# A change to a kernel

A Trainium2 kernel in raw Bass. Each change is traced through the code before it is run; then its result is given, and at the end why.

## The inputs

The reference program's inputs, by name, type and shape:

~~~text
dense_ctx: float32 [2048, 16]
ids: int32 [2048, 39]
tbl_0: float32 [1000, 64]
tbl_1: float32 [1000, 64]
tbl_2: float32 [12500, 64]
tbl_3: float32 [1250, 64]
tbl_4: float32 [12500, 64]
tbl_5: float32 [125000, 64]
tbl_6: float32 [125000, 64]
tbl_7: float32 [12500, 64]
tbl_8: float32 [12500, 64]
tbl_9: float32 [1000, 64]
tbl_10: float32 [125000, 64]
tbl_11: float32 [1250, 64]
tbl_12: float32 [1250, 64]
tbl_13: float32 [1000, 64]
tbl_14: float32 [1250, 64]
tbl_15: float32 [1250, 64]
tbl_16: float32 [1000, 64]
tbl_17: float32 [1000, 64]
tbl_18: float32 [1250, 64]
tbl_19: float32 [1000, 64]
tbl_20: float32 [1250, 64]
tbl_21: float32 [12500, 64]
tbl_22: float32 [12500, 64]
tbl_23: float32 [1000, 64]
tbl_24: float32 [1000, 64]
tbl_25: float32 [1250, 64]
tbl_26: float32 [1000, 64]
tbl_27: float32 [1250, 64]
tbl_28: float32 [1000, 64]
tbl_29: float32 [12500, 64]
tbl_30: float32 [1250, 64]
tbl_31: float32 [1250, 64]
tbl_32: float32 [1000, 64]
tbl_33: float32 [1000, 64]
tbl_34: float32 [1250, 64]
tbl_35: float32 [1000, 64]
tbl_36: float32 [1000, 64]
tbl_37: float32 [1250, 64]
tbl_38: float32 [1250, 64]
W_top1: float32 [757, 512]
b_top1: float32 [512]
W_top2: float32 [512, 256]
b_top2: float32 [256]
W_top3: float32 [256, 1]
~~~

## The kernel

This version passes the check below. Parts that the changes do not touch are left out, as marked.

~~~python
import numpy as np
import concourse.bass as bass
from concourse import mybir
from contextlib import ExitStack
P = 128
B = 2048
T = B // P
VOCAB = [1000, 1000, 12500, 1250, 12500, 125000, 125000, 12500, 12500, 1000, 125000, 1250, 1250,
         1000, 1250, 1250, 1000, 1000, 1250, 1000, 1250, 12500, 12500, 1000, 1000, 1250, 1000, 1250,
         1000, 12500, 1250, 1250, 1000, 1000, 1250, 1000, 1000, 1250, 1250]
NF = len(VOCAB)
D = 64
ND = NF // 2
NPAIR = NF * ND
NDENSE = 16
K1 = 6
# ... lines 17 to 20 left out
M2 = N2 // P
TT = 2
NB = TT * P
STEPS = T // TT
N_BIG = 1
# ... lines 26 to 33 stand in the diff
BIG_COLS = -(-12500 // BIG_LOW)
def plan():
    big = [f for f in range(NF) if VOCAB[f] > 1250]
    big.sort(key=lambda f: VOCAB[f])
    streamed, gathered = big[:N_BIG], big[N_BIG:]
# ... lines 39 to 50 left out
GATHERED, STREAMED, GROUPS = plan()
NG = len(GATHERED)
NS = len(GROUPS)
NQ = NS + N_BIG
ORDER = GATHERED + [f for group in GROUPS for f, _ in group] + STREAMED
F = NF - NG
KF = 4 * F + 1
SMALL = F - N_BIG
BASE = [sum(len(g) for g in GROUPS[:q]) for q in range(NQ)]
LANES = P // AHEAD
ONE_AT = P - 1
assert N_BIG == 1 and F <= LANES and BASE[NS - 1] + 4 <= LANES
BIG_PIECES = [min(ROWS_PER_PIECE, BIG_COLS - c) for c in range(0, BIG_COLS, ROWS_PER_PIECE)]
CENTRE = (P // 2, BIG_COLS // 2)
def build(nc, ids, dense, tables, small_rows, big_rows, coef, const, w1, w2, b2, w3, out):
# ... lines 66 to 70 left out
    AX = mybir.AxisListType
    with ExitStack() as ctx:
        def sb(name, shape, dt=f32):
            return ctx.enter_context(nc.sbuf_tensor(name, shape, dt))
        def bank(name):
            return ctx.enter_context(nc.psum_tensor(name, [P, 2 * NB], f32))
        def sem(name):
            return ctx.enter_context(nc.semaphore(name))
        ids_sb = sb("ids_sb", [P, T, NF], i32)
        index = sb("index", [P, 2, TT, NG], i32)
        rows = sb("rows", [P, 2, TT, NG * D])
        digits = sb("digits", [P, T, 2 * F], i32)
        feat = sb("feat", [P, T, KF])
        featT = sb("featT", [P, T * P], f32r)
        coef_raw = sb("coef_raw", [P, NQ * 2 * P], mybir.dt.int16)
# ... lines 86 to 92 stand in the diff
        piece = sb("piece", [P, PIECE_SLOTS, ROWS_PER_PIECE * D])
# ... lines 94 to 100 stand in the diff
        z = sb("z", [P, 2, TT, COLS])
        dense_sb = sb("dense_sb", [P, T, NDENSE])
        ident = sb("ident", [P, P])
        w1_raw = sb("w1_raw", [P, K1, N1])
        w2_raw = sb("w2_raw", [P, M1, N2])
        w1_hi, w1_lo = sb("w1_hi", [P, K1, N1], f32r), sb("w1_lo", [P, K1, N1], f32r)
        w2_hi, w2_lo = sb("w2_hi", [P, M1, N2], f32r), sb("w2_lo", [P, M1, N2], f32r)
        b2_sb = sb("b2_sb", [P, M2])
        w3_sb = sb("w3_sb", [P, M2])
# ... lines 110 to 112 left out
        y = sb("y", [P, T])
        zt_ps = [bank("zt_ps0"), bank("zt_ps1")]
        h1_ps = [bank("h1_ps0"), bank("h1_ps1")]
        h2_ps = bank("h2_ps")
# ... lines 117 to 130 stand in the diff
        digits_made, feat_made, featT_done, featT_made = (sem("digits_made"), sem("feat_made"),
# ... lines 132 to 138 stand in the diff
                                                    sem("kept_made"))
        looked_done, looked_copied = sem("looked_done"), sem("looked_copied")
        back_done, looked_made = sem("back_done"), sem("looked_made")
        summed, s_doubled, z_made, dense_copied = (sem("summed"), sem("s_doubled"), sem("z_made"),
                                                   sem("dense_copied"))
        w1_hi_made, w2_hi_made, w1_split, w2_split = (sem("w1_hi_made"), sem("w2_hi_made"),
                                                      sem("w1_split"), sem("w2_split"))
# ... lines 146 to 158 stand in the diff
        def _(sp):
# ... lines 160 to 183 stand in the diff
        @block.gpsimd
        def _(pool):
            def gather(g, slot):
                nc.gpsimd.tensor_copy(index[:, slot, :, :],
                                      ids_sb[:, bass.ds(g * TT, TT), 0:NG]).then_inc(index_made, 1)
                pool.wait_ge(index_made, g + 1)
                pool.nop(nofuse=True)
                for t in range(TT):
                    for f in range(NG):
# ... lines 193 to 195 left out
                        ).then_inc(gathered[slot], 16)
            nc.gpsimd.memset(ident[:, :], 0.0).then_inc(ident_zero, 1)
# ... lines 198 to 200 left out
            nc.gpsimd.memset(windows[:, :, :], 0.0).then_inc(windows_zero, 1)
            nc.gpsimd.memset(z[:, :, :, NPAIR + NDENSE:NPAIR + NDENSE + 1], 1.0).then_inc(pad_made, 1)
            nc.gpsimd.memset(z[:, :, :, NPAIR + NDENSE + 1:COLS], 0.0).then_inc(pad_made, 1)
            pool.wait_ge(ids_in, 16)
            gather(0, 0)
            gather(1, 1)
            with pool.Fori(0, (STEPS - 2) // 2) as i:
                for slot in range(2):
                    g = 2 * i + 2 + slot
                    pool.wait_ge(summed, TT * (g - 1))
# ... lines 211 to 217 stand in the diff
                                        ALU.bitwise_and).then_inc(digits_made, 1)
                nc.vector.tensor_scalar(digits[:, :, F + SMALL:2 * F], big, 7, None,
                                        ALU.logical_shift_right).then_inc(digits_made, 1)
                nc.vector.tensor_scalar(digits[:, :, 0:SMALL], small, 5, None,
                                        ALU.logical_shift_right).then_inc(digits_made, 1)
                nc.vector.tensor_scalar(digits[:, :, F:F + SMALL], small, SMALL_LOW - 1, None,
# ... lines 224 to 242 stand in the diff
                to = sums[:, q, col:col + count] if q < NS else table[:, q, col:col + count]
# ... lines 244 to 257 stand in the diff
                if q < NS:
                    dve.wait_ge(table_made, q + 1)
                else:
                    dve.wait_ge(table_zero, 1)
                    dve.wait_ge(piece_summed, summed_by_vector(len(pieces) - 1))
                nc.vector.tensor_copy(table_hi[:, q, :], table[:, q, :]).then_inc(table_hi_made, 1)
            def table_low(q):
                dve.wait_ge(table_hi_made, q + 1)
                nc.vector.tensor_tensor(table_lo[:, q, :], table[:, q, :], table_hi[:, q, :].bitcast(f32),
# ... lines 267 to 273 stand in the diff
                nc.vector.tensor_tensor(kept_parts[:, slot, :, :],
                                        onehot[:, slot, 1:2, :].bitcast(f32).broadcast_to((P, 2, NB)),
                                        sel_ps[:, :].rearrange("p (h b) -> p h b", h=2),
                                        ALU.mult).then_inc(kept_made, 1)
            def row_sums(g, slot, t, uses):
                dve.wait_ge(gathered[slot], TT * NG * 16 * uses)
                nc.vector.tensor_reduce(s[:, bass.ds(g * TT + t, 1), 0:NG],
                                        rows[:, slot, t, :].rearrange("p (o f d) -> p o f d", o=1, d=D),
                                        axis=AX.X, op=ALU.add).then_inc(summed, 1)
            def double(g, looks):
                dve.wait_ge(summed, TT * (g + 1))
                dve.wait_ge(looked_made, TT * looks)
                nc.vector.tensor_copy(s[:, bass.ds(g * TT, TT), NF:NF + ND],
                                      s[:, bass.ds(g * TT, TT), 0:ND]).then_inc(s_doubled, 1)
                dve.wait_ge(s_doubled, g + 1)
            def pairs(g, slot, t):
                window = bass.AP(s, 1, [[T * (NF + ND), P], [NF + ND, T], [1, ND], [1, NF]])
                now = bass.ds(g * TT + t, 1)
                nc.vector.tensor_tensor(
                    z[:, slot, t:t + 1, 0:NPAIR].rearrange("p t (d i) -> p t d i", d=ND),
                    s[:, now, 0:NF].unsqueeze(2).broadcast_to((P, 1, ND, NF)),
                    window[:, now], ALU.mult).then_inc(z_made, 1)
            def zt_low(g, parity, c):
                dve.wait_ge(zt_hi_made, 3 * g + c + 1)
                part = slice(2 * c * NB, 2 * (c + 1) * NB)
                nc.vector.tensor_tensor(zt_lo[:, part], zt_ps[(3 * parity + c) % 2][:, :],
                                        zt_hi[:, part].bitcast(f32), ALU.subtract).then_inc(zt_lo_made, 1)
            def h1_low(g, c):
                dve.wait_ge(h1_hi_made, 2 * g + c + 1)
                part = slice(2 * c * NB, 2 * (c + 1) * NB)
                nc.vector.scalar_tensor_tensor(out=h1_lo[:, part], in0=h1_ps[c][:, :], scalar=0.0,
                                               in1=h1_hi[:, part].bitcast(f32),
                                               op0=ALU.max, op1=ALU.subtract).then_inc(h1_lo_made, 1)
            def step(g, parity, looking, uses, looks):
# ... lines 308 to 333 left out
                if more:
                    zt_low(g + 1, nxt, 1)
                keeps(8, NQ)
                if more:
                    zt_low(g + 1, nxt, 2)
# ... lines 339 to 413 stand in the diff
                nc.scalar.activation(z[:, slot, :, NPAIR:NPAIR + NDENSE], dense_sb[:, bass.ds(g * TT, TT), :],
                                     ACT.Copy).then_inc(dense_copied, 1)
            def zt_high(g, parity, c):
                act.wait_ge(zt_done, 3 * g + c + 1)
                nc.scalar.activation(zt_hi[:, 2 * c * NB:2 * (c + 1) * NB],
                                     zt_ps[(3 * parity + c) % 2][:, :], ACT.Copy).then_inc(zt_hi_made, 1)
# ... lines 420 to 423 left out
            def step(g, parity, looking, more):
                def hots(first, last):
                    if looking:
                        for q in range(first, last):
                            n = AHEAD * NQ + g * NQ + q
                            act.wait_ge(kept_made, n - 1)
                            one_hot(n, a_ps, q % 2)
                hots(0, 3)
                h1_high(g, 0)
                if more:
                    dense_copy(g + 1, 1 - parity)
                hots(3, 7)
                h1_high(g, 1)
                hots(7, 8)
                if more:
                    zt_high(g + 1, 1 - parity, 0)
                    zt_high(g + 1, 1 - parity, 1)
                hots(8, NQ)
# ... lines 442 to 489 stand in the diff
            for g in range(LOOKING, STEPS):
                step(g, g % 2, False, g + 1 < STEPS)
        @block.tensor
        def _(pe):
            def select_inputs(q, g, bank_):
                for side in range(2):
                    last = nc.tensor.matmul(bank_[:, side * NB:(side + 1) * NB], coef_sb[0:KF, q, side, :],
                                            featT[0:KF, bass.ds(g * NB, NB)], start=True, stop=True)
                last.then_inc(a_done, 1)
# ... lines 499 to 505 stand in the diff
                    last = nc.tensor.matmul(sel_ps[:, half * NB:(half + 1) * NB], part[:, q, :],
                                            onehot[:, slot, 0, :], start=True, stop=True)
                last.then_inc(sel_done, 1)
            def window(q, values, lane, lanes):
# ... lines 510 to 528 stand in the diff
                    pe.wait_ge(zt_lo_made, 3 * g + c - 1)
                for k in range(2):
                    for t in range(TT):
                        last = nc.tensor.transpose(
                            zt_ps[(3 * parity + c) % 2][:, (k * TT + t) * P:(k * TT + t + 1) * P],
                            z[:, parity, t, (2 * c + k) * P:(2 * c + k + 1) * P], ident[:, :])
                last.then_inc(zt_done, 1)
            def product(out_ap, lhs, rhs, n_chunks, chunks, m):
                terms = [(0, 0), (0, 1), (1, 0)]
                for k in chunks:
                    for a, b in terms:
                        last = nc.tensor.matmul(out_ap, lhs[a][:, k, m * P:(m + 1) * P],
# ... lines 541 to 544 left out
            def first_layer(m, half):
                last = product(h1_ps[m // 2][:, (m % 2) * NB:(m % 2 + 1) * NB], (w1_hi, w1_lo),
                               (zt_hi, zt_lo), K1, range(3 * half, 3 * half + 3), m)
                if m % 2 and half:
                    last.then_inc(h1_done, 1)
            def second_layer(m, half):
                last = product(h2_ps[:, m * NB:(m + 1) * NB], (w2_hi, w2_lo), (h1_hi, h1_lo), M1,
                               range(2 * half, 2 * half + 2), m)
                if m == M2 - 1 and half:
                    last.then_inc(h2_done, 1)
            def head(g):
                pe.wait_ge(zt_lo_made, 3 * g + 2)
                first_layer(0, 0)
            def step(g, parity, looking, more):
                def look(q):
# ... lines 560 to 562 left out
                    pe.wait_ge(onehot_made, n + 1)
                    if q + 1 < NQ:
                        select_inputs(q + 1, g + AHEAD, a_ps)
                    if q > 0:
# ... lines 567 to 573 stand in the diff
                    select_inputs(0, g + AHEAD, a_ps)
                pe.wait_ge(zt_lo_made, 3 * (g + 1))
                for n in range(1, 2 * M1):
                    first_layer(n // 2, n % 2)
                    look(n - 1)
                if more:
                    pe.wait_ge(z_made, TT * (g + 2))
# ... lines 581 to 593 left out
                if looking:
                    pe.wait_ge(kept_made, AHEAD * NQ + (g + 1) * NQ)
                    collect_parts(NQ - 1, (NQ - 1) % 2).then_inc(looked_done, 1)
                second_layer(1, 1)
# ... lines 598 to 654 stand in the diff
            for g in range(LOOKING, STEPS):
                step(g, g % 2, False, g + 1 < STEPS)
def pair_rows():
    number = {}
# ... lines 659 to 687 left out
def constants():
    blocks = np.zeros((P, NS, 4), np.float32)
# ... lines 690 to 692 left out
    ones4 = np.zeros((P, 4), np.float32)
    for j in range(4):
        ones4[j * SMALL_LOW:(j + 1) * SMALL_LOW, j] = 1
    centre = np.zeros((P, 2 * F), np.float32)
# ... lines 697 to 703 stand in the diff
    nc = bacc.Bacc("TRN2", target_bir_lowering=False, num_devices=1)
    arrays = {}
    def put(name, a):
        a = np.ascontiguousarray(a)
        arrays[f"in_{name}"] = a
        return nc.dram_tensor(f"in_{name}", a.shape, mybir.dt.from_np(a.dtype), kind="ExternalInput").ap()
    w1 = np.asarray(inputs["W_top1"])
    laid = np.zeros((COLS, N1), w1.dtype)
    laid[:NPAIR] = w1[pair_rows()]
    laid[NPAIR:NPAIR + NDENSE] = w1[NPAIR:]
    laid[NPAIR + NDENSE] = np.asarray(inputs["b_top1"])
    small = np.zeros((NS, P, SMALL_LOW * D), np.float32)
    for q, group in enumerate(GROUPS):
# ... lines 717 to 722 stand in the diff
        padded[:VOCAB[f]] = np.asarray(inputs[f"tbl_{f}"])
        big[x] = padded.reshape(BIG_COLS, BIG_LOW, D).transpose(1, 0, 2)
    args = [put("ids", np.asarray(inputs["ids"])[:, ORDER]), put("dense_ctx", inputs["dense_ctx"]),
            [put(f"tbl_{f}", inputs[f"tbl_{f}"]) for f in GATHERED],
# ... lines 727 to 735 left out
~~~

## The check

Each version is built for the chip and then run in the instruction-level simulator with its race detector on. The run must end, and the outputs must be finite and agree with the reference within bounds. A version can fail by a data race, a semaphore race, a deadlock, NaN or inf, wrong values, a read of memory that it has not written, or a refusal by the build. The simulator fills memory that was never written with NaN and refuses most reads of bytes that still belong to an earlier tile.

## Change 1, to the kernel above

~~~diff
--- before.py
+++ after.py
@@ -26,8 +26,13 @@
 AHEAD = 4
 ROWS_PER_PIECE = 32
 PIECE_SLOTS = 4
-ON_SCALAR = (2, 4, 6)
-A_RING = 4
+ON_SCALAR = (8,)
+ROW_TURNS = (14, 15)
+BIG_TURNS = (16, 24, 30, 32)
+ON_TENSOR = (3, 5, 7)
+BIG_AFTER = {4: (0,), 6: (1,), 8: (2, 3)}
+A_RING = 2
+HOT_RING = 4
 SEL_RING = 3
 SMALL_LOW = 32
 BIG_LOW = P
@@ -86,7 +91,8 @@
         coef_sb = sb("coef_sb", [P, NQ, 2, P], f32r)
         const_sb = sb("const_sb", [P, const.shape[1]])
         blocks = const_sb[:, 0:4 * NS].rearrange("p (q j) -> p q j", j=4)
-        centre = const_sb[:, 4 * NS + 5:4 * NS + 5 + 2 * F]
+        halves = const_sb[:, 4 * NS + 5:4 * NS + 7]
+        centre = const_sb[:, 4 * NS + 7:4 * NS + 7 + 2 * F]
         windows = sb("windows", [P, 2, 2 * P + 4])
         windows_r = sb("windows_r", [P, 2, 2 * P + 4], f32r)
         looked_T = sb("looked_T", [P, NB])
@@ -94,7 +100,7 @@
         sums = sb("sums", [P, NS, SMALL_LOW])
         table = sb("table", [P, NQ, P])
         table_hi, table_lo = sb("table_hi", [P, NQ, P], f32r), sb("table_lo", [P, NQ, P], f32r)
-        onehot = sb("onehot", [P, A_RING, 2, NB], f32r)
+        onehot = sb("onehot", [P, HOT_RING, 2, NB], f32r)
         kept = sb("kept", [P, SEL_RING, NB])
         kept_parts = sb("kept_parts", [P, 2, 2, NB], f32r)
         s = sb("s", [P, T, NF + ND])
@@ -117,14 +123,19 @@
         a_ps = bank("a_ps")
         sel_ps = bank("sel_ps")
         s_ps = bank("s_ps")
-        a_banks = [a_ps, zt_ps[0], zt_ps[1], h2_ps]
+        a_banks = [a_ps, h2_ps]
         sel_banks = [sel_ps, h1_ps[0], h1_ps[1]]
         looked_ps = s_ps[:, 0:NB]
+        first_ps = zt_ps[0][0:LANES, 0:NB]
+        back_first = zt_ps[1][:, 0:NB].rearrange("p (t e f) -> p t e f", t=TT, f=LANES)
         back_ps = s_ps[:, NB:2 * NB].rearrange("p (t e f) -> p t e f", t=TT, f=LANES)
-        ids_in, const_in, coef_in = sem("ids_in"), sem("const_in"), sem("coef_in")
+        featT_banks = [zt_ps[0], zt_ps[1], zt_ps[1], zt_ps[1]]
+        row_ps = sel_ps[:, NB:NB + len(ON_TENSOR) * SMALL_LOW]
+        ids_in, const_in = sem("ids_in"), sem("const_in")
+        coef_in = [sem("coef_in0"), sem("coef_in1")]
+        w1_in = [sem("w1_in0"), sem("w1_in1")]
         piece_in = [sem(f"piece_in{n}") for n in range(PIECE_SLOTS)]
-        dense_in, w1_in, w2_in, small_in, y_out = (sem("dense_in"), sem("w1_in"), sem("w2_in"),
-                                                   sem("small_in"), sem("y_out"))
+        dense_in, w2_in, small_in, y_out = sem("dense_in"), sem("w2_in"), sem("small_in"), sem("y_out")
         gathered = [sem("gathered0"), sem("gathered1")]
         ident_zero, ident_made, pad_made, index_made = (sem("ident_zero"), sem("ident_made"),
                                                         sem("pad_made"), sem("index_made"))
@@ -132,7 +143,8 @@
                                                           sem("featT_done"), sem("featT_made"))
         coef_made, table_zero, ones_made = sem("coef_made"), sem("table_zero"), sem("ones_made")
         windows_zero, windows_made = sem("windows_zero"), sem("windows_made")
-        piece_summed, row_summed = sem("piece_summed"), sem("row_summed")
+        piece_summed, row_summed, tensor_summed = (sem("piece_summed"), sem("row_summed"),
+                                                   sem("tensor_summed"))
         table_made, table_hi_made, table_split = (sem("table_made"), sem("table_hi_made"),
                                                   sem("table_split"))
         a_done, onehot_made, sel_done, kept_made = (sem("a_done"), sem("onehot_made"), sem("sel_done"),
@@ -146,13 +158,33 @@
         zt_done, zt_hi_made, zt_lo_made = sem("zt_done"), sem("zt_hi_made"), sem("zt_lo_made")
         h1_done, h1_hi_made, h1_lo_made = sem("h1_done"), sem("h1_hi_made"), sem("h1_lo_made")
         h2_done, h2_made, y_done, y_made = sem("h2_done"), sem("h2_made"), sem("y_done"), sem("y_made")
-        pieces = [(q, 0, SMALL_LOW) for q in range(NS)]
-        for x in range(N_BIG):
-            pieces += [(NS + x, ROWS_PER_PIECE * c, n) for c, n in enumerate(BIG_PIECES)]
+        pieces = []
+        for q in range(NS):
+            pieces.append((q, 0, SMALL_LOW))
+            for c in BIG_AFTER.get(q, ()):
+                pieces.append((NS, ROWS_PER_PIECE * c, BIG_PIECES[c]))
+        assert len(pieces) == NS + len(BIG_PIECES)
+        def piece_of(q, c=0):
+            return [n for n, (of, _, _) in enumerate(pieces) if of == q][c]
         def summed_by_vector(n):
-            return sum(2 if q < NS else 1 for q, _, _ in pieces[:n + 1] if q not in ON_SCALAR)
+            return sum(2 if q < NS else 1 for q, _, _ in pieces[:n + 1] if q not in ON_SCALAR + ON_TENSOR)
         def summed_by_scalar(n):
             return SMALL_LOW * sum(q in ON_SCALAR for q, _, _ in pieces[:n + 1])
+        def summed_by_tensor(n):
+            return sum(q in ON_TENSOR for q, _, _ in pieces[:n + 1])
+        LAST = NQ - 2
+        turns = [(q, e) for q in range(LAST) for e in range(AHEAD)]
+        turns += [(q, 0) for q in (LAST, LAST + 1)]
+        FIRST_DONE = len(turns) - 1
+        turns += [(q, e) for e in range(1, AHEAD) for q in (LAST, LAST + 1)]
+        def first_turn(q):
+            return [of for of, _ in turns].index(q)
+        def share(n, q, total, start, count):
+            turn = n - (first_turn(q) - start)
+            if not 0 <= turn < count:
+                return range(0)
+            return range(total * turn // count, total * (turn + 1) // count)
+        COEF_FIRST = 2 * 2 * P
         LOOKING = STEPS - AHEAD
         block = ctx.enter_context(nc.Block())
         @block.sync
@@ -160,24 +192,31 @@
             sp.dma_start(ids_sb[:, :, :], ids.rearrange("(p t) f -> p t f", t=T)).then_inc(ids_in, 16)
             sp.dma_start(const_sb[:, :], const).then_inc(const_in, 16)
             for n, (q, col, count) in enumerate(pieces):
+                if n == 0:
+                    sp.dma_start(coef_raw[0:KF, 0:COEF_FIRST], coef[:, 0:COEF_FIRST]).then_inc(
+                        coef_in[0], 16)
                 if n == 1:
-                    sp.dma_start(coef_raw[0:KF, :], coef).then_inc(coef_in, 16)
+                    sp.dma_start(coef_raw[0:KF, COEF_FIRST:], coef[:, COEF_FIRST:]).then_inc(
+                        coef_in[1], 16)
                 if n >= PIECE_SLOTS:
                     if pieces[n - PIECE_SLOTS][0] in ON_SCALAR:
                         sp.wait_ge(row_summed, summed_by_scalar(n - PIECE_SLOTS))
+                    elif pieces[n - PIECE_SLOTS][0] in ON_TENSOR:
+                        sp.wait_ge(tensor_summed, summed_by_tensor(n - PIECE_SLOTS))
                     else:
                         sp.wait_ge(piece_summed, summed_by_vector(n - PIECE_SLOTS))
                 src = (small_rows[q] if q < NS
                        else big_rows[q - NS][:, col * D:(col + count) * D])
                 sp.dma_start(piece[:, n % PIECE_SLOTS, 0:count * D], src).then_inc(
                     piece_in[n % PIECE_SLOTS], 16)
-                if n == PIECE_SLOTS:
-                    sp.dma_start(w1_raw[:, :, :], w1.rearrange("(k p) n -> p k n", p=P)).then_inc(w1_in, 16)
-                    sp.dma_start(w2_raw[:, :, :], w2.rearrange("(k p) n -> p k n", p=P)).then_inc(w2_in, 16)
-                    sp.dma_start(dense_sb[:, :, :],
-                                 dense.rearrange("(p t) d -> p t d", t=T)).then_inc(dense_in, 16)
-                    sp.dma_start(b2_sb[:, :], b2).then_inc(small_in, 16)
-                    sp.dma_start(w3_sb[:, :], w3).then_inc(small_in, 16)
+            w1_chunks = w1.rearrange("(k p) n -> p k n", p=P)
+            for half in range(2):
+                part = slice(half * K1 // 2, (half + 1) * K1 // 2)
+                sp.dma_start(w1_raw[:, part, :], w1_chunks[:, part, :]).then_inc(w1_in[half], 16)
+            sp.dma_start(dense_sb[:, :, :], dense.rearrange("(p t) d -> p t d", t=T)).then_inc(dense_in, 16)
+            sp.dma_start(w2_raw[:, :, :], w2.rearrange("(k p) n -> p k n", p=P)).then_inc(w2_in, 16)
+            sp.dma_start(b2_sb[:, :], b2).then_inc(small_in, 16)
+            sp.dma_start(w3_sb[:, :], w3).then_inc(small_in, 16)
             sp.wait_ge(y_made, STEPS)
             sp.dma_start(out.rearrange("(p t) o -> p (t o)", t=T), y[:, :]).then_inc(y_out, 16)
             sp.wait_ge(y_out, 16)
@@ -211,7 +250,7 @@
                     gather(g, slot)
         @block.vector
         def _(dve):
-            def features():
+            def make_digits():
                 dve.wait_ge(ids_in, 16)
                 small, big = ids_sb[:, :, NG:NF - N_BIG], ids_sb[:, :, NF - N_BIG:NF]
                 nc.vector.tensor_scalar(digits[:, :, SMALL:F], big, BIG_LOW - 1, None,
@@ -224,19 +263,14 @@
                                         ALU.bitwise_and).then_inc(digits_made, 1)
                 dve.wait_ge(const_in, 16)
                 dve.wait_ge(digits_made, 4)
-                nc.vector.tensor_tensor(feat[:, :, 0:2 * F], digits[:, :, :],
-                                        centre.unsqueeze(1).broadcast_to((P, T, 2 * F)),
+            def features_of(half):
+                now = slice(half * T // 2, (half + 1) * T // 2)
+                nc.vector.tensor_tensor(feat[:, now, 0:2 * F], digits[:, now, :],
+                                        centre.unsqueeze(1).broadcast_to((P, T // 2, 2 * F)),
                                         ALU.subtract).then_inc(feat_made, 1)
-                dve.wait_ge(feat_made, 2)
-                nc.vector.tensor_tensor(feat[:, :, 2 * F:4 * F], feat[:, :, 0:2 * F], feat[:, :, 0:2 * F],
-                                        ALU.mult).then_inc(feat_made, 1)
-            def parts_of(q):
-                if q in ON_SCALAR:
-                    return []
-                if q < NS:
-                    half = SMALL_LOW // 2
-                    return [(q, 0, half), (q, half, half)]
-                return [(n, col, count) for n, (of, col, count) in enumerate(pieces) if of == q]
+                dve.wait_ge(feat_made, 2 + 2 * half)
+                nc.vector.tensor_tensor(feat[:, now, 2 * F:4 * F], feat[:, now, 0:2 * F],
+                                        feat[:, now, 0:2 * F], ALU.mult).then_inc(feat_made, 1)
             def sum_part(q, n, col, count):
                 dve.wait_ge(piece_in[n % PIECE_SLOTS], 16 * (n // PIECE_SLOTS + 1))
                 at = col if q < NS else 0
@@ -244,14 +278,23 @@
                 nc.vector.tensor_reduce(
                     to, piece[:, n % PIECE_SLOTS, at * D:(at + count) * D].rearrange("p (r d) -> p r d", d=D),
                     axis=AX.X, op=ALU.add).then_inc(piece_summed, 1)
+            def sum_half(q, half):
+                sum_part(q, piece_of(q), half * SMALL_LOW // 2, SMALL_LOW // 2)
+            def sum_big(c):
+                sum_part(NS, piece_of(NS, c), ROWS_PER_PIECE * c, BIG_PIECES[c])
             def place(q):
+                own = sums[:, q, :]
                 if q in ON_SCALAR:
-                    dve.wait_ge(row_summed, summed_by_scalar(q))
+                    dve.wait_ge(row_summed, summed_by_scalar(piece_of(q)))
+                elif q in ON_TENSOR:
+                    dve.wait_ge(tensor_summed, summed_by_tensor(piece_of(q)))
+                    at = ON_TENSOR.index(q) * SMALL_LOW
+                    own = row_ps[:, at:at + SMALL_LOW]
                 else:
-                    dve.wait_ge(piece_summed, summed_by_vector(q))
+                    dve.wait_ge(piece_summed, summed_by_vector(piece_of(q)))
                 nc.vector.tensor_tensor(
                     table[:, q, :].rearrange("p (j c) -> p j c", j=4),
-                    sums[:, q, :].unsqueeze(1).broadcast_to((P, 4, SMALL_LOW)),
+                    own.unsqueeze(1).broadcast_to((P, 4, SMALL_LOW)),
                     blocks[:, q, :].unsqueeze(2).broadcast_to((P, 4, SMALL_LOW)),
                     ALU.mult).then_inc(table_made, 1)
             def table_high(q):
@@ -267,7 +310,7 @@
                                         ALU.subtract).then_inc(table_split, 1)
             def keep(n):
                 dve.wait_ge(sel_done, n + 1)
-                nc.vector.tensor_tensor(kept[:, n % SEL_RING, :], onehot[:, n % A_RING, 1, :].bitcast(f32),
+                nc.vector.tensor_tensor(kept[:, n % SEL_RING, :], onehot[:, n % HOT_RING, 1, :].bitcast(f32),
                                         sel_banks[n % SEL_RING][:, 0:NB], ALU.mult).then_inc(kept_made, 1)
             def keep_parts(n, slot):
                 dve.wait_ge(sel_done, n + 1)
@@ -339,75 +382,101 @@
                 if fetched and not looking:
                     for t in range(TT):
                         row_sums(g + 2, parity, t, uses)
+            def w1_low(half):
+                part = slice(half * K1 // 2, (half + 1) * K1 // 2)
+                dve.wait_ge(w1_hi_made, half + 1)
+                nc.vector.tensor_tensor(w1_lo[:, part, :], w1_raw[:, part, :], w1_hi[:, part, :].bitcast(f32),
+                                        ALU.subtract).then_inc(w1_split, 1)
             nc.vector.memset(feat[:, :, 4 * F:KF], 1.0).then_inc(feat_made, 1)
             nc.vector.memset(table[:, NS:NQ, BIG_COLS:P], 0.0).then_inc(table_zero, 1)
-            features()
+            make_digits()
+            features_of(0)
+            for half in range(2):
+                sum_half(0, half)
+            place(0)
+            table_high(0)
+            table_low(0)
+            features_of(1)
             dve.wait_ge(windows_zero, 1)
             nc.vector.tensor_copy(windows[:, 0, ONE_AT:ONE_AT + 4],
                                   const_sb[:, 4 * NS:4 * NS + 4]).then_inc(ones_made, 1)
             nc.vector.tensor_copy(windows[:, 1, ONE_AT:ONE_AT + 1],
                                   const_sb[:, 4 * NS + 4:4 * NS + 5]).then_inc(ones_made, 1)
-            for part in parts_of(0):
-                sum_part(0, *part)
-            place(0)
-            table_high(0)
-            table_low(0)
-            for q in range(NQ):
+            for n, (q, e) in enumerate(turns[:FIRST_DONE + 1]):
                 ahead = q + 1
-                parts = parts_of(ahead) if ahead < NQ else []
-                for e in range(AHEAD):
-                    if e < len(parts):
-                        sum_part(ahead, *parts[e])
-                    if e == AHEAD - 2 and ahead < NS:
+                if ahead < NS:
+                    if e < 2 and ahead not in ON_SCALAR + ON_TENSOR:
+                        sum_half(ahead, e)
+                    if e == 2:
                         place(ahead)
-                    if e == AHEAD - 1 and ahead < NS:
+                    if e == 3:
                         table_high(ahead)
-                    keep(q * AHEAD + e)
-                if ahead < NQ:
-                    if ahead >= NS:
-                        table_high(ahead)
-                    table_low(ahead)
-                if q in (2, 7):
-                    for t in range(TT):
-                        row_sums(q // 7, q // 7, t, 1)
-                if q == 8:
-                    dve.wait_ge(w1_hi_made, 1)
-                    nc.vector.tensor_tensor(w1_lo[:, :, :], w1_raw[:, :, :], w1_hi[:, :, :].bitcast(f32),
-                                            ALU.subtract).then_inc(w1_split, 1)
-                    dve.wait_ge(w2_hi_made, 1)
-                    nc.vector.tensor_tensor(w2_lo[:, :, :], w2_raw[:, :, :], w2_hi[:, :, :].bitcast(f32),
-                                            ALU.subtract).then_inc(w2_split, 1)
+                        table_low(ahead)
+                if n in BIG_TURNS:
+                    sum_big(BIG_TURNS.index(n))
+                if n == BIG_TURNS[-1]:
+                    table_high(NS)
+                    table_low(NS)
+                if n in ROW_TURNS:
+                    row_sums(0, 0, ROW_TURNS.index(n), 1)
+                keep(n)
+            keep(FIRST_DONE + 1)
+            keep(FIRST_DONE + 2)
+            keep(FIRST_DONE + 3)
             double(0, 1)
+            pairs(0, 0, 0)
+            keep(FIRST_DONE + 4)
+            pairs(0, 0, 1)
+            for n in range(FIRST_DONE + 5, len(turns)):
+                keep(n)
+            w1_low(0)
+            zt_low(0, 0, 0)
+            w1_low(1)
+            zt_low(0, 0, 1)
+            zt_low(0, 0, 2)
+            dve.wait_ge(w2_hi_made, 1)
+            nc.vector.tensor_tensor(w2_lo[:, :, :], w2_raw[:, :, :], w2_hi[:, :, :].bitcast(f32),
+                                    ALU.subtract).then_inc(w2_split, 1)
             for t in range(TT):
-                pairs(0, 0, t)
-            for c in range(3):
-                zt_low(0, 0, c)
+                row_sums(1, 1, t, 1)
             with dve.Fori(0, LOOKING // 2) as i:
                 for j in range(2):
-                    step(2 * i + j, j, True, i + 2, 2 * i + j + 1)
+                    step(2 * i + j, j, True, i + 2, 2 * i + j + 2)
             for g in range(LOOKING, STEPS):
-                step(g, g % 2, False, g // 2 + 2, min(g, LOOKING) + 1)
+                step(g, g % 2, False, g // 2 + 2, min(g, LOOKING) + 2)
         @block.scalar
         def _(act):
             def one_hot(n, bank_, slot):
                 act.wait_ge(a_done, n + 1)
                 nc.scalar.activation(onehot[:, slot, :, :].rearrange("p a b -> p (a b)"), bank_[:, :],
                                      ACT.Relu).then_inc(onehot_made, 1)
-            def copy_looked(lanes, count):
+            def copy_looked(source, lanes, count):
                 act.wait_ge(looked_done, count)
-                nc.scalar.activation(looked_T[0:lanes, :], looked_ps[0:lanes, :], ACT.Copy).then_inc(
-                    looked_copied, 1)
-            def place_looked(g, steps, count):
+                nc.scalar.activation(looked_T[0:lanes, :], source, ACT.Copy).then_inc(looked_copied, 1)
+            def place_looked(g, source, lane, steps, count):
                 act.wait_ge(back_done, count)
                 for t in range(TT):
-                    last = nc.scalar.activation(
+                    nc.scalar.activation(
                         s[:, bass.ds(g * TT, steps * TT), NG:NF].rearrange(
                             "p (e t) f -> p e t f", t=TT)[:, :, t, :],
-                        back_ps[:, t, 0:steps, 0:F], ACT.Copy).then_inc(looked_made, 1)
-            def sum_rows(q, first, last):
-                act.wait_ge(piece_in[q % PIECE_SLOTS], 16 * (q // PIECE_SLOTS + 1))
-                for row in range(first, last):
-                    there = piece[:, q % PIECE_SLOTS, row * D:(row + 1) * D]
+                        source[:, t, lane:lane + steps, 0:F], ACT.Copy).then_inc(looked_made, 1)
+            def w1_high(half):
+                part = slice(half * K1 // 2, (half + 1) * K1 // 2)
+                act.wait_ge(w1_in[half], 16)
+                nc.scalar.activation(w1_hi[:, part, :], w1_raw[:, part, :], ACT.Copy).then_inc(w1_hi_made, 1)
+            def coefs(first, last, half):
+                act.wait_ge(coef_in[half], 16)
+                nc.scalar.activation(coef_sb[0:KF, :, :, :].rearrange("p q a m -> p (q a m)")[:, first:last],
+                                     coef_raw[0:KF, first:last], ACT.Copy).then_inc(coef_made, 1)
+            def feature_copy(c):
+                act.wait_ge(featT_done, c + 1)
+                nc.scalar.activation(featT[0:KF, c * 4 * P:(c + 1) * 4 * P], featT_banks[c][0:KF, :],
+                                     ACT.Copy).then_inc(featT_made, 1)
+            def sum_rows(q, rows_):
+                slot = piece_of(q) % PIECE_SLOTS
+                act.wait_ge(piece_in[slot], 16 * (piece_of(q) // PIECE_SLOTS + 1))
+                for row in rows_:
+                    there = piece[:, slot, row * D:(row + 1) * D]
                     nc.scalar.activation(there, there, ACT.Copy,
                                          accum_out=sums[:, q, row:row + 1]).then_inc(row_summed, 1)
             def dense_copy(g, slot):
@@ -442,48 +511,50 @@
                 if more:
                     zt_high(g + 1, 1 - parity, 2)
                 if looking:
-                    copy_looked(LANES, g + 2)
+                    copy_looked(looked_ps[0:LANES, :], LANES, g + 3)
                 act.wait_ge(h2_done, g + 1)
                 for m in range(M2):
                     nc.scalar.activation(h2[:, m, :], h2_ps[:, m * NB:(m + 1) * NB], ACT.Relu,
                                          bias=b2_sb[:, m:m + 1]).then_inc(h2_made, 1)
                 if looking:
-                    place_looked(g + AHEAD, 1, g + 2)
+                    place_looked(g + AHEAD, back_ps, 0, 1, g + 3)
                 act.wait_ge(y_done, g + 1)
                 nc.scalar.activation(y[:, bass.ds(g * TT, TT)], h2_ps[:, 0:TT], ACT.Copy).then_inc(y_made, 1)
-            act.wait_ge(coef_in, 16)
-            nc.scalar.activation(coef_sb[0:KF, :, :, :].rearrange("p q a m -> p (q a m)"), coef_raw[0:KF, :],
-                                 ACT.Copy).then_inc(coef_made, 1)
-            act.wait_ge(ones_made, 2)
-            nc.scalar.activation(windows_r[:, :, :], windows[:, :, :], ACT.Copy).then_inc(windows_made, 1)
-            for c in range(T // 4):
-                act.wait_ge(featT_done, c + 1)
-                nc.scalar.activation(featT[0:KF, c * 4 * P:(c + 1) * 4 * P], zt_ps[c % 2][0:KF, :],
-                                     ACT.Copy).then_inc(featT_made, 1)
-            for q in range(NQ):
-                if q == 7:
-                    act.wait_ge(w1_in, 16)
-                    nc.scalar.activation(w1_hi[:, :, :], w1_raw[:, :, :], ACT.Copy).then_inc(w1_hi_made, 1)
-                    act.wait_ge(w2_in, 16)
-                    nc.scalar.activation(w2_hi[:, :, :], w2_raw[:, :, :], ACT.Copy).then_inc(w2_hi_made, 1)
-                for e in range(AHEAD):
-                    n = q * AHEAD + e
-                    if n >= A_RING:
-                        act.wait_ge(kept_made, n - A_RING + 1)
-                    one_hot(n, a_banks[n % A_RING], n % A_RING)
-                    for ahead in (1, 2):
-                        if q + ahead in ON_SCALAR:
-                            turn, turns = (2 - ahead) * AHEAD + e, 2 * AHEAD - 2
-                            if turn < turns:
-                                sum_rows(q + ahead, SMALL_LOW * turn // turns,
-                                         SMALL_LOW * (turn + 1) // turns)
-            copy_looked(P, 1)
-            place_looked(0, AHEAD, 1)
+            feature_copy(0)
+            coefs(0, COEF_FIRST, 0)
+            feature_copy(1)
+            for n, (q, e) in enumerate(turns):
+                if n == 1:
+                    coefs(COEF_FIRST, NQ * 2 * P, 1)
+                if n == 2:
+                    act.wait_ge(ones_made, 2)
+                    nc.scalar.activation(windows_r[:, :, :], windows[:, :, :],
+                                         ACT.Copy).then_inc(windows_made, 1)
+                if n == FIRST_DONE + 6:
+                    place_looked(0, back_first, 0, 1, 1)
+                if n >= HOT_RING:
+                    act.wait_ge(kept_made, n - HOT_RING + 1)
+                one_hot(n, a_banks[n % A_RING], n % HOT_RING)
+                if n in (3, 8):
+                    feature_copy(2 if n == 3 else 3)
+                if n == FIRST_DONE + 4:
+                    copy_looked(first_ps, LANES, 1)
+                for summed_group in ON_SCALAR:
+                    rows_ = share(n, summed_group, SMALL_LOW, 10, 8)
+                    if rows_:
+                        sum_rows(summed_group, rows_)
+            copy_looked(looked_ps, P, 2)
+            w1_high(0)
             act.wait_ge(dense_in, 16)
+            dense_copy(0, 0)
+            zt_high(0, 0, 0)
+            w1_high(1)
+            zt_high(0, 0, 1)
+            place_looked(1, back_ps, 1, AHEAD - 1, 2)
+            act.wait_ge(w2_in, 16)
+            nc.scalar.activation(w2_hi[:, :, :], w2_raw[:, :, :], ACT.Copy).then_inc(w2_hi_made, 1)
+            zt_high(0, 0, 2)
             act.wait_ge(small_in, 32)
-            dense_copy(0, 0)
-            for c in range(3):
-                zt_high(0, 0, c)
             with act.Fori(0, LOOKING // 2) as i:
                 for j in range(2):
                     step(2 * i + j, j, True, True)
@@ -499,7 +570,7 @@
             def select(n, q):
                 for half, part in enumerate((table_hi, table_lo)):
                     last = nc.tensor.matmul(sel_banks[n % SEL_RING][:, 0:NB], part[:, q, :],
-                                            onehot[:, n % A_RING, 0, :], start=(half == 0), stop=(half == 1))
+                                            onehot[:, n % HOT_RING, 0, :], start=(half == 0), stop=(half == 1))
                 last.then_inc(sel_done, 1)
             def select_parts(q, slot):
                 for half, part in enumerate((table_hi, table_lo)):
@@ -510,19 +581,41 @@
                 first = ONE_AT - BASE[q] - lane
                 return values[:, int(q >= NS), first:first + lanes]
             def collect(n, q, e):
-                return nc.tensor.matmul(looked_ps, window(q, windows, e * LANES, P),
-                                        kept[:, n % SEL_RING, :], start=(n == 0), stop=(n == AHEAD * NQ - 1))
+                of_first = [n for n, (_, e) in enumerate(turns) if e == 0]
+                of_others = [n for n, (_, e) in enumerate(turns) if e > 0]
+                numbers, to, lane, lanes = ((of_first, first_ps, 0, LANES) if e == 0 else
+                                            (of_others, looked_ps, e * LANES, P))
+                last = nc.tensor.matmul(to, window(q, windows, lane, lanes), kept[:, n % SEL_RING, :],
+                                        start=(n == numbers[0]), stop=(n == numbers[-1]))
+                if n == numbers[-1]:
+                    last.then_inc(looked_done, 1)
+            def sum_rows(q, chunks):
+                slot = piece_of(q) % PIECE_SLOTS
+                pe.wait_ge(piece_in[slot], 16 * (piece_of(q) // PIECE_SLOTS + 1))
+                at = ON_TENSOR.index(q) * SMALL_LOW
+                for c in chunks:
+                    last = nc.tensor.matmul(row_ps[:, at + 2 * c:at + 2 * c + 2],
+                                            piece[:, slot, c * P:(c + 1) * P], halves, start=True, stop=True)
+                if c == SMALL_LOW // 2 - 1:
+                    last.then_inc(tensor_summed, 1)
             def collect_parts(q, slot):
                 for half in range(2):
                     last = nc.tensor.matmul(looked_ps[0:LANES, :], window(q, windows_r, 0, LANES),
                                             kept_parts[:, slot, half, :], start=(q == 0 and half == 0),
                                             stop=(q == NQ - 1 and half == 1))
                 return last
-            def turn_back(count):
+            def turn_back(target, count):
                 pe.wait_ge(looked_copied, count)
                 for t in range(TT):
-                    last = nc.tensor.transpose(s_ps[:, NB + t * P:NB + (t + 1) * P],
+                    last = nc.tensor.transpose(target[:, t, :, :].rearrange("p e f -> p (e f)"),
                                                looked_T[:, t * P:(t + 1) * P], ident[:, :])
+                last.then_inc(back_done, 1)
+            def turn_first():
+                pe.wait_ge(looked_copied, 1)
+                for t in range(TT):
+                    last = nc.tensor.transpose(zt_ps[1][:, t * P:t * P + LANES],
+                                               looked_T[0:LANES, t * P:(t + 1) * P],
+                                               ident[0:LANES, 0:LANES])
                 last.then_inc(back_done, 1)
             def transpose_z(g, parity, c, first=False):
                 if not (first and c < 2):
@@ -567,7 +660,7 @@
                         pe.wait_ge(kept_made, n)
                     select_parts(q, q % 2)
                     if q == 1:
-                        pe.wait_ge(looked_copied, g + 1)
+                        pe.wait_ge(looked_copied, g + 2)
                     if q > 0:
                         collect_parts(q - 1, (q - 1) % 2)
                 if looking:
@@ -598,57 +691,68 @@
                 if more:
                     head(g + 1)
                 if looking:
-                    turn_back(g + 2)
+                    turn_back(back_ps, g + 3)
                 pe.wait_ge(h2_made, M2 * (g + 1))
                 for t in range(TT):
                     for m in range(M2):
                         last = nc.tensor.matmul(h2_ps[:, t:t + 1], h2[:, m, t * P:(t + 1) * P],
                                                 w3_sb[:, m:m + 1], start=(m == 0), stop=(m == M2 - 1))
                 last.then_inc(y_done, 1)
+            def turn_features(c):
+                pe.wait_ge(feat_made, 3 if c < 2 else 5)
+                if c == 3:
+                    pe.wait_ge(featT_made, 3)
+                for t in range(4):
+                    last = nc.tensor.transpose(featT_banks[c][0:KF, t * P:(t + 1) * P],
+                                               feat[:, 4 * c + t, :], ident[:, :])
+                last.then_inc(featT_done, 1)
             pe.wait_ge(ident_made, 1)
-            pe.wait_ge(feat_made, 3)
-            for c in range(T // 4):
-                if c >= 2:
-                    pe.wait_ge(featT_made, c - 1)
-                for t in range(4):
-                    last = nc.tensor.transpose(zt_ps[c % 2][0:KF, t * P:(t + 1) * P], feat[:, 4 * c + t, :],
-                                               ident[:, :])
-                last.then_inc(featT_done, 1)
-            pe.wait_ge(featT_made, T // 4)
+            turn_features(0)
+            turn_features(1)
+            pe.wait_ge(featT_made, 2)
             pe.wait_ge(coef_made, 1)
-            turns = [(q, e) for q in range(NQ) for e in range(AHEAD)]
-            for n in range(A_RING - 1):
+            for n in range(A_RING):
                 select_inputs(*turns[n], a_banks[n])
             for n, (q, e) in enumerate(turns):
-                later = n + A_RING - 1
+                pe.wait_ge(onehot_made, n + 1)
+                later = n + A_RING
                 if later < len(turns):
-                    if n > 0:
-                        pe.wait_ge(onehot_made, n)
+                    if turns[later][0] == 2 and turns[later][1] == 0:
+                        pe.wait_ge(coef_made, 2)
                     select_inputs(*turns[later], a_banks[later % A_RING])
-                pe.wait_ge(onehot_made, n + 1)
+                if n == FIRST_DONE + 4:
+                    turn_first()
                 if n >= SEL_RING:
                     pe.wait_ge(kept_made, n - SEL_RING + 1)
-                if e == 0:
+                if n == first_turn(q):
                     pe.wait_ge(table_split, q + 1)
                 select(n, q)
+                if n in (0, 6):
+                    turn_features(2 if n == 0 else 3)
+                if n == 2:
+                    pe.wait_ge(ones_made, 2)
+                    pe.wait_ge(const_in, 16)
                 if n >= 2:
-                    if n == 2:
-                        pe.wait_ge(windows_made, 1)
                     pe.wait_ge(kept_made, n - 1)
                     collect(n - 2, *turns[n - 2])
+                for summed_group in ON_TENSOR:
+                    chunks = share(n, summed_group, SMALL_LOW // 2, 8, 6)
+                    if chunks:
+                        sum_rows(summed_group, chunks)
             for n in range(len(turns) - 2, len(turns)):
                 pe.wait_ge(kept_made, n + 1)
-                last = collect(n, *turns[n])
-            last.then_inc(looked_done, 1)
-            turn_back(1)
+                collect(n, *turns[n])
             pe.wait_ge(pad_made, 2)
             pe.wait_ge(z_made, TT)
             pe.wait_ge(dense_copied, 1)
-            for c in range(3):
-                transpose_z(0, 0, c, first=True)
-            pe.wait_ge(w1_split, 1)
+            transpose_z(0, 0, 0, first=True)
+            transpose_z(0, 0, 1, first=True)
+            turn_back(back_ps, 2)
+            transpose_z(0, 0, 2, first=True)
+            pe.wait_ge(w1_split, 2)
+            head(0)
+            pe.wait_ge(windows_made, 1)
             pe.wait_ge(w2_split, 1)
-            head(0)
             with pe.Fori(0, LOOKING // 2) as i:
                 for j in range(2):
                     step(2 * i + j, j, True, True)
@@ -697,7 +801,10 @@
     centre[:, SMALL:F] = CENTRE[0]
     centre[:, F + SMALL:] = CENTRE[1]
     one = np.ones((P, 1), np.float32)
-    return np.concatenate([blocks.reshape(P, -1), ones4, one, centre], axis=1)
+    halves = np.zeros((P, 2), np.float32)
+    for h in range(2):
+        halves[h * D:(h + 1) * D, h] = 1
+    return np.concatenate([blocks.reshape(P, -1), ones4, one, halves, centre], axis=1)
 def kernel(**inputs):
     import concourse.bacc as bacc
     from concourse.bass_utils import run_bass_kernel_spmd as run
@@ -717,6 +824,8 @@
         for f, base in group:
             flat = np.asarray(inputs[f"tbl_{f}"]).reshape(-1)
             small[q, base:].reshape(-1)[:flat.size] = flat
+        if q in ON_TENSOR:
+            small[q] = small[q].reshape(P, SMALL_LOW // 2, 2, D).transpose(2, 3, 1, 0).reshape(P, -1)
     big = np.zeros((N_BIG, P, BIG_COLS, D), np.float32)
     for x, f in enumerate(STREAMED):
         padded = np.zeros((BIG_COLS * BIG_LOW, D), np.float32)
~~~

### Trace

1. The hunks, in order:
- Constants: ON_SCALAR (8,), ON_TENSOR (3,5,7), A_RING 2, HOT_RING 4, turn numbers.
- `halves` in const_sb; `centre` moves two columns; `onehot` sized by HOT_RING.
- Banks: a_banks = a_ps, h2_ps; `first_ps` in zt_ps[0]; `back_first` in zt_ps[1]; `featT_banks`; `row_ps` in sel_ps. coef_in and w1_in are split; tensor_summed is new.
- `pieces` interleaved; `turns` reordered.
- Sync: coef and w1 in two parts each, weights after all pieces.
- Vector: features in halves, `place` may read row_ps, new prologue, `looks` + 1.
- Scalar: new prologue; looked_done and back_done waits + 1.
- Tensor: `collect` in two groups, `sum_rows`, `turn_first`, `turn_features`.
- Host: `halves`, relayout of the ON_TENSOR groups.

2. Numbers. NF = 39, ten large tables, NG = 9, F = 30, KF = 121, NB = 256, T = 16. The grouping lines are left out. `BIG_AFTER` key 8 with the assert needs NS ≥ 9, and `BIG_TURNS[-1]` = 32 right after table 8 fits NS = 9, NQ = 10, which the rest assumes. Then FIRST_DONE = 33 and there are 40 turns. Pieces 0..12 are q0, q1, q2, q3, q4, B0, q5, q6, B1, q7, q8, B2, B3. Each `bank` is [128, 512] f32, 2 KiB a partition, one whole bank.

3. Does piece_summed count in the order `summed_by_vector` assumes? Vector sums q0 (2), q1 at turns 0–1 (4), q2 at 4–5 (6), q4 at 12–13 (8), B0 at 16 (9), q6 at 20–21 (11), B1 at 24 (12), B2 at 30 (13), B3 at 32 (14). This is piece order, and `table_high(NS)` waits for 14. table_high runs for 0..8 and then 9, so table_split reaches q + 1 in order.

4. Can the piece ring lock? Tensor sums q3 at turns 4–9, q5 at 12–17, q7 at 20–25; Scalar sums q8 at 22–29. Piece 6 needs piece_summed 6 (vector turn 5), used at turn 12. Piece 7 needs tensor_summed 1 (turn 9), used at 20. Piece 9 needs 9 (turn 16), used at 20. Piece 10 needs tensor_summed 2 (turn 17), used at 22. Piece 12 needs 12 (turn 24), used at 32. `place` runs at turns 10, 18, 26, 30, each one turn after its producer ends; tensor turn 25 needs only kept_made 24. Every wait points backwards.

5. Features. feat_made goes memset 1, subtract 2, multiply 3, subtract 4, multiply 5, matching `2 + 2 * half` and `3 if c < 2 else 5`. `turn_features(2)` rewrites zt_ps[1] after `pe.wait_ge(featT_made, 2)`, and chunk 3 after `featT_made, 3`. The prologue reads featT columns 0–1023, chunks 0 and 1, covered by that first wait. `collect(0)` writes zt_ps[0] after the same wait. Chunks 2 and 3 are read only in the loop, with no direct featT_made wait; the order rests on later onehot_made increments from ScalarE's FIFO queue, a lesser risk.

6. A ring and hot ring. `select_inputs` for n + 2 overwrites a_banks[n % 2] after `pe.wait_ge(onehot_made, n + 1)`. `one_hot(n)` overwrites slot n % 4 after kept_made n − 3, and keep(n − 4) itself followed sel_done. Group 2 coefficients wait for `coef_made, 2`, made at scalar turn 1. These hold.

7. The tail. collect(33) at tensor turn 35 gives looked_done 1; the scalar copy at turn 37 gives looked_copied 1; `turn_first` at turn 37 gives back_done 1; `place_looked` before scalar turn 39 gives looked_made 2, which `double(0, 1)` needs. Scalar turn 38 needs kept_made 35, and vector has reached 37 before `double`. `back_first[:, t, 0:1, 0:30]` lies inside columns t·128..+32 that `turn_first` wrote. `transpose_z(0, 0, 1)` reuses zt_ps[1] after z_made 2, which follows looked_made 2. The second `copy_looked` waits for looked_done 2, raised after `turn_first`. Loop counts g + 3 and g + 2 follow from the two prologue rounds. No cycle appears.

8. New operands. `sum_rows` takes an fp32 [128, 128] stationary from `piece`, `halves` [128, 2] from const_sb after `pe.wait_ge(const_in, 16)`, and writes two PSUM columns. Partition h·64 + d, column c·128 + p holds row 2c + h of p, so output column 2c + h is that row's sum. `place` has one PSUM input. Its `start=True` clears the bits of sel_ps, but never between the two matmuls of one `select`, so no sum is broken.

9. Where does row_ps live? `row_ps = sel_ps[:, NB:NB + len(ON_TENSOR) * SMALL_LOW]` is columns 256–351 of sel_ps, on all 128 partitions. `sel_banks = [sel_ps, h1_ps[0], h1_ps[1]]`, so `keep(n)` with n % 3 = 0 reads `sel_banks[0][:, 0:NB]`, the same bank and all four quadrants. Is a `sum_rows` write ordered against those reads?

10. Tensor turn 4: `select(4, 1)`, `pe.wait_ge(kept_made, n - 1)` = 3, `collect(2)`, then `sum_rows(3, range(0, 2))`. kept_made 3 covers keeps 0, 1, 2 only. onehot_made 5 carries only kept_made 1, and piece_in[3] at 16 comes from a DMA with no wait. keep(3) waits only for `sel_done` 4, raised at turn 3. Neither side waits for the other, so VectorE may read sel_ps[0:256] while TensorE writes sel_ps[256:260].

11. The same gap repeats. At turn 6 `select(6)` raises sel_done 7, releasing keep(6) on sel_ps just as `sum_rows` writes there. Turns 7, 9, 12, 13, 15, 16, 21, 22, 24 and 25 have it too. The reverse also occurs: `place(5)` at vector turn 18 reads row_ps while `select(18)` writes sel_ps[0:256] after only kept_made 16 and 17. `place(3)` is safe, since select(12) waits for table_split 4.

12. The Trainium skill, "PSUM — Partial Sum Buffer", states that two engines on one bank and quadrant collide even at disjoint columns, and that guards must go by bank. The bytes here are disjoint, so the finding is a bank conflict and not a byte overlap.

13. Weighing. Counts, deadlock and operand checks close in steps 3 to 8. The unordered TensorE write and VectorE read of sel_ps exist on every schedule and are first met at turn 4, ahead of the indirect featT order of step 5. A pass would need a detector that looks only at bytes. The forecast is a data race, as a PSUM bank conflict on sel_ps.

Verdict before the run: it fails with a data race (chance of passing: 20 in 100).

### Result

The version failed with a data race.

~~~text
PsumBankConflict: PSUM bank conflict (core 0): PE WRITE(sel_ps) and the earlier DVE READ(sel_ps) both use PSUM bank 6, partitions 0-31, and nothing orders them: the earlier instruction is DVE instruction #26 and engine PE is only synchronized with DVE instructions through #25.
Prior Instruction I-410 : DVE TensorTensor wait:S[sel_done]>=4 out=[dt.float32@kept_set:[[768, 128], [1, 256]]] in=[dt.float32@onehot_set+1792:[[2048, 128], [1, 256]], dt.float32@sel_ps_set:[[512, 128], [1, 256]]] op=AluOpType.mult  update:S[kept_made]++1
Current Instruction I-1458 :  PE Matmult wait:S[piece_in3]>=16 out=[dt.float32@sel_ps_set+256:[[512, 128], [1, 2]]] in=[dt.float32@const_sb_set+41:[[103, 128], [1, 2]], dt.float32@piece_set+6144:[[8192, 128], [1, 128]]] start_tensor_calc=True stop_tensor_calc=True tile_size=(128, 128) tile_position=(0, 0) 
~~~

## Trying a fix

Steps 9 to 11 found it: I-1458 is the first `sum_rows` matmul at `sel_ps` column 256, I-410 is `keep(3)`, released by `sel_done` 4. `row_ps` needs a bank free of `keep` and `select`: `zt_ps[1]`, once `feature_copy(3)` has read it.

~~~diff
--- before.py
+++ after.py
@@ -131,5 +131,5 @@
         back_ps = s_ps[:, NB:2 * NB].rearrange("p (t e f) -> p t e f", t=TT, f=LANES)
         featT_banks = [zt_ps[0], zt_ps[1], zt_ps[1], zt_ps[1]]
-        row_ps = sel_ps[:, NB:NB + len(ON_TENSOR) * SMALL_LOW]
+        row_ps = zt_ps[1][:, NB:NB + len(ON_TENSOR) * SMALL_LOW]
         ids_in, const_in = sem("ids_in"), sem("const_in")
         coef_in = [sem("coef_in0"), sem("coef_in1")]
@@ -592,4 +592,5 @@
             def sum_rows(q, chunks):
                 slot = piece_of(q) % PIECE_SLOTS
+                pe.wait_ge(featT_made, T // 4)
                 pe.wait_ge(piece_in[slot], 16 * (piece_of(q) // PIECE_SLOTS + 1))
                 at = ON_TENSOR.index(q) * SMALL_LOW
@@ -737,5 +738,5 @@
                     collect(n - 2, *turns[n - 2])
                 for summed_group in ON_TENSOR:
-                    chunks = share(n, summed_group, SMALL_LOW // 2, 8, 6)
+                    chunks = share(n, summed_group, SMALL_LOW // 2, 4, 3)
                     if chunks:
                         sum_rows(summed_group, chunks)
~~~

Sums now run at turns 8 to 10, 16 to 18 and 24 to 26, after `turn_features(3)` at turn 6. `featT_made` 4 needs only scalar turn 8, and `place` waits at vector turns 10, 18 and 26, so no cycle forms. `table_split` and `kept_made` order each `place` before later writes, `turn_first` included. The wait also covers the loop's `featT` reads. What remains is a second fault in this large change that the first one hid. Chance of passing: 80 in 100.

The patched version passed the check.

The run confirms the cure: `row_ps` now shares no bank with `keep` or `select`, and `featT_made` 4 orders `feature_copy(3)` before the first sum. It does not prove either other hunk alone, and the patched version was not run on a chip. Given up are the spread of each group's sums over six turns, now three, and the start at turn 4, now turn 8. The new wait also covers the `featT` reads of step 5.

## Why change 1 failed

The rule comes from the Trainium skill, "PSUM — Partial Sum Buffer": two engines may not use one bank and quadrant unordered, even at disjoint columns. In the passing kernel `sel_ps` took only select writes in the prologue, guarded by `pe.wait_ge(kept_made, n - SEL_RING + 1)`. A chip would be harmed where the two accesses overlap: the skill page reports a collision error and wrong data for the reader (not run).

The trace in hindsight. The trace's forecast was right. Steps 9 and 10 decided it and named the reported pair. Step 10 left out turn 4's wait for `table_split` 2, which reaches `table_low(1)`, the vector instruction just before `keep(3)`, and so does not order `keep(3)` either. Step 4 holds for the failing version on a recount. Step 11 is false at "after only kept_made 16 and 17": at turn 18 the wait for 17 comes after `select(18)`, so only 16 stands before it, and the conflict with `place(5)` remained. It is gone with the move. Step 5 is false for chunk 2: `turn_features(3)` waits for `featT_made` 3, which counts `feature_copy(2)`, so only chunk 3 lacked a direct wait. Step 2 guessed NS = 9 from left-out lines; offset 41 = 4 × 9 + 5 in the message confirms it. The result settles that the check goes by bank.

To carry over. When a change places a new matmul output in spare columns of a PSUM bank already in use, list every read and write by other engines in the same quadrants of that bank, and find, turn by turn, a wait that orders each against the new write. Do the same for the new read of that output against the other engines' accesses. Disjoint columns do not count.
